# Vision transformer tower with top-4 routed experts and soft-slot experts

A Trainium2 kernel in raw Bass, and a series of changes to it. Each change is traced through the code, then its result is given.

The kernel embeds 576 tokens, runs two attention layers, a routed expert layer of 32 experts plus one shared expert, and a soft-slot expert layer of 2048 slots. Each of the five engines has its own instruction stream, and named semaphores with counted waits order them. The routed experts run as 66 units (33 experts times two token chunks): TensorE fills banks 3 to 6, ScalarE applies `silu`, VectorE forms `act_p`, Pool applies the gate into `act_m`, and ScalarE and VectorE split the result into three bf16 `parts` for the second product. The soft-slot layer keeps its logits in `L`, gathers tokens through `Eb` and `Dp`, turns and multiplies slots pair by pair in banks 0 to 3, and combines them through `CT`. Most SBUF scratch is carved from one tensor, `r1`, whose regions are reused from phase to phase.

## The inputs

The reference program's inputs, by name, type and shape:

~~~text
x: float32 [16, 3, 96, 96]
L0_tok_W: float32 [768, 256]
L0_tok_b: float32 [256]
L0_attn_Wq: float32 [256, 256]
L0_attn_Wk: float32 [256, 256]
L0_attn_Wv: float32 [256, 256]
L0_attn_Wo: float32 [256, 256]
L0_attn_bo: float32 [256]
L0_attn_rel_emb: float32 [32, 16]
L0_ffn_gate_w: bfloat16 [32, 256]
L0_ffn_bias: float32 [32]
L0_ffn_W1: bfloat16 [32, 256, 128]
L0_ffn_W3: bfloat16 [32, 256, 128]
L0_ffn_W2: bfloat16 [32, 128, 256]
L0_ffn_sw1: bfloat16 [128, 256]
L0_ffn_sw3: bfloat16 [128, 256]
L0_ffn_sw2: bfloat16 [256, 128]
L1_attn_w_qkv: float32 [768, 256]
L1_attn_w_out: float32 [256, 256]
L1_attn_b_out: float32 [256]
L1_ffn_phi_w: float32 [2048, 256]
L1_ffn_phi_b: float32 [2048]
L1_ffn_expert_w: float32 [64, 256, 256]
L1_ffn_expert_b: float32 [64, 256]
~~~

## The kernel

This version passes the check below. Parts that the changes do not touch are left out, as marked.

~~~python
from contextlib import ExitStack
import concourse.bass as bass
from concourse import mybir
ALU = mybir.AluOpType
ACT = mybir.ActivationFunctionType
AX = mybir.AxisListType
F32 = mybir.dt.float32
F16 = mybir.dt.float16
BF16 = mybir.dt.bfloat16
U32 = mybir.dt.uint32
I32 = mybir.dt.int32
P = 128
NIMG, SEQ = 16, 36
TOK = NIMG * SEQ
D = 256
KD = D // P
TILES = -(-TOK // P)
TPAD = TILES * P
LAST = TOK - (TILES - 1) * P
HEADS, DH = 16, 16
HH = HEADS // KD
GROUP = NIMG // 2
GT = GROUP * SEQ
SLOT = 64
PAIRS = NIMG // 2
PATCH_K = 768 // P
NEXP, TOPK, CAP = 32, 4, 256
CHUNKS = [(0, 256), (256, TOK - 256)]
SE, SP = 64, 32
NP_ = SE * SP
NPT = NP_ // P
HALF = NP_ // 2
PAIRS_OF_SLOTS = NPT // 2
EPS = 1e-5
TURNED = ((0, 2 * P), (2 * P, TPAD))
SCALE = DH ** -0.5
MOE_W = 2 * KD * P + D
MOE_CHUNK = 3
PARTS = 6
MOE_LAG = 6
GATE_LAG = 3
TURN_AT = 6
BIAS_FIRST = 6
PHI_FIRST = 36
UNITS = 2 * (NEXP + 1)
EW_SLOTS = 32
C_SCALE = 1024.0
W_SCALE = 256.0
SPLIT = ((0, 0), (0, 1), (1, 0))
EW_DMA = 2
BUCKETS = 32
CF = {}
CB = {}
# ... lines 54 to 58 left out
CF_W = _at
# ... lines 60 to 63 left out
CB_W = _at + _at % 2
class Chain:
    def __init__(self, eng, sem):
        self.eng, self.sem, self.n = eng, sem, 0
    def mark(self, ins):
        ins.then_inc(self.sem, 1)
        self.n += 1
        return self.n
    def need(self, n):
        self.eng.wait_ge(self.sem, n)
    def link(self, ins):
        self.need(self.mark(ins))
def build(nc, a, out):
    ctx = ExitStack()
    with ctx:
        def sb(name, shape, dt=F32):
            return ctx.enter_context(nc.sbuf_tensor("sb_" + name, shape, dt))
        def sem(name):
            return ctx.enter_context(nc.semaphore(name))
        bank = [ctx.enter_context(nc.psum_tensor(f"bank{i}", [P, 512], F32)) for i in range(8)]
# ... lines 84 to 89 left out
        tokb = sb("tokb", [P, KD])
        attn_b = sb("attn_b", [P, D])
        route_b = sb("route_b", [P, NEXP])
        relp = sb("relp", [96, HEADS], BF16)
# ... lines 94 to 102 left out
        mv = sb("mv", [P, 8, 2])
        ln = sb("ln", [P, 5, 16])
        ew = sb("ew", [P, EW_SLOTS, KD, D])
        moe_slots = -(-(NEXP + 1) * MOE_W // (2 * KD * D))
# ... lines 107 to 111 left out
        def carve(at, *shape):
            n = 1
            for s in shape:
                n *= s
            v = r1[:, at:at + n]
            assert at + n <= R1, (at, shape)
            if len(shape) > 1:
                names = "abcdef"[:len(shape)]
                v = v.rearrange("p (" + " ".join(names) + ") -> p " + " ".join(names),
                                **{x: s for x, s in zip(names[1:], shape[1:])})
            return v
        patches = carve(0, PATCH_K, TOK)
        tokw = carve(PATCH_K * TOK, PATCH_K, D)
        BD = carve(0, 4, GROUP, HH, SEQ)
# ... lines 126 to 131 left out
        pad1 = at - KD * TPAD - KD * NIMG * SLOT
        S0 = carve(pad1, 3, HEADS, SEQ)
        bias0 = carve(at, HEADS, SEQ); at += HEADS * SEQ
        Pb = carve(at, 2, HEADS // 2, 2, SLOT); at += 2 * HEADS * SLOT
        PT = carve(at, 2, HEADS // 2, 2, SEQ); at += 2 * HEADS * SEQ
        sm0 = carve(at, 3, 3, HEADS); at += 9 * HEADS
        at = low
        Qs = carve(at, 2, 4, GT); at += 8 * GT
        E1 = carve(at, 3, 2, 2, 4, SEQ); at += 12 * 4 * SEQ
        dn1 = xhi[:, 0, 0:8 * SEQ].bitcast(F32).rearrange("p (a b) -> p a b", a=2)
        at = 0
        act_s = carve(at, 2, 320); at += 640
        act_p = carve(at, GATE_LAG + 1, 320); at += (GATE_LAG + 1) * 320
        act_m = carve(at, 3, 320); at += 960
        act_r = carve(at, 2, 320); at += 640
        parts = carve(at, PARTS * 3 * 160).bitcast(BF16).rearrange("p (u j n) -> p u j n", u=PARTS, j=3)
        at += PARTS * 3 * 160
        gbc = carve(at, 3, TOK); at += 3 * TOK
        gT = carve(at, TPAD); at += TPAD
        rsc = carve(at, 8, TILES, NEXP); at += 8 * TILES * NEXP
        rmask = carve(at, TILES * NEXP // 2); at += TILES * NEXP // 2
        rmax = carve(at, TILES, 8); at += 8 * TILES
        ridx = carve(at, TILES, 8); at += 8 * TILES
        req = carve(at, TILES, NEXP, TOPK); at += TILES * NEXP * TOPK
        rsum = carve(at, 2, TILES); at += 2 * TILES
# ... lines 157 to 159 left out
        L = carve(at, TILES, NP_); at += TILES * NP_
        Eb = carve(at, 3, HALF)
        Dp = carve(at + 3 * HALF, 3 * HALF).bitcast(F16).rearrange("p (b j n) -> p b j n", b=3, j=2)
        CT = carve(at, 2 * NPT * P).bitcast(F16).rearrange("p (b j n t) -> p b j n t", b=2, j=2, n=NPT)
# ... lines 164 to 170 left out
        smC = carve(at, TILES, 3, SP); at += 3 * TILES * SP
        Xs = Yt
        AW_SLOTS, PHI_SLOTS, BIAS_SLOTS = 6, NP_ // D, NP_ // (2 * KD * D)
        PARTS_AT = 8
        UPPER_AT = PARTS_AT + PHI_SLOTS
        def slot_floats(e0, e1):
            return ew[:, e0:e1].rearrange("p a b c -> p (a b c)")
# ... lines 178 to 182 left out
        PHI_E = PARTS_AT - BIAS_SLOTS
        UPPER_E = PHI_E + PHI_SLOTS
        AW_E = UPPER_E + EW_SLOTS - UPPER_AT
        PARTS_E = AW_E + AW_SLOTS
        AGAIN = PARTS_E + BIAS_SLOTS + PHI_SLOTS
# ... lines 188 to 193 left out
        def units_below(slot):
            return 2 * -(-(slot - ew_first) * KD * D * 2 // MOE_W)
        gT_dram = nc.dram_tensor("gT_scratch", [NEXP, TOK], F32, kind="Internal").ap()
        S = {}
        def s(name):
            if name not in S:
                S[name] = sem(name)
            return S[name]
# ... lines 202 to 220 left out
        def tiles(t):
            return P if t < TILES - 1 else LAST
        def rows(b, t):
            return bank[b + t // 2][:, (t % 2) * D:(t % 2 + 1) * D]
        def eighth(q):
            return q // 4, slice(q % 4 * 512, (q % 4 + 1) * 512)
        def piece(g, dh):
            return dh * 2 + g
        @block.sync
        def _(sp):
# ... lines 231 to 235 left out
            sp.dma_start(tokb[:, :], a["tok_b"]).then_inc(s("ld_const"), 16)
            sp.dma_start(attn_b[:, :], a["bo0"].partition_broadcast(P)).then_inc(s("ld_const"), 16)
            sp.dma_start(route_b[:, :], a["route_b"].partition_broadcast(P)).then_inc(s("ld_const"), 16)
            sp.dma_start(relf[:, 0, :], a["rel_emb"]).then_inc(s("ld_const"), 16)
# ... lines 240 to 256 left out
            for e in range(NEXP):
                if e >= 3:
                    sp.wait_ge(s("m_ok"), 2 * (e - 1))
                sp.dma_start(gbc[:, e % 3, :], gT_dram[e].partition_broadcast(P)).then_inc(ld_g[e % 3], 16)
            ewd = a["expert_w"].rearrange("n (k p) h -> p n k h", p=P)
            def load_experts(e0, e1):
# ... lines 263 to 268 left out
            def slot_bias(hf):
                for j in range(4):
                    sp.dma_start(ebr[hf][32 * j:32 * j + 32].rearrange("p n d -> p (n d)"),
                                 a["expert_b"][j, hf * NPT // 2 * D:(hf + 1) * NPT // 2 * D]
                                 .partition_broadcast(32)).then_inc(ld_eb[hf], 16)
# ... lines 274 to 276 left out
            load_experts(PHI_E, UPPER_E)
            sp.wait_ge(s("w2_used"), UNITS)
            sp.dma_start(attn_b[:, :], a["bo1"].partition_broadcast(P)).then_inc(s("ld_bo1"), 16)
            load_experts(UPPER_E, AW_E - 4)
            sp.wait_ge(s("rope_ok"), 8)
# ... lines 282 to 300 left out
        def _(pe):
            mm = nc.tensor.matmul
            def proj(b, w, g, dh, src=hT):
                for k in range(KD):
                    m = mm(bank[b][:, 0:GT], aw[:, w, k, dh * P:(dh + 1) * P], src[:, k, g * GT:(g + 1) * GT],
                           start=(k == 0), stop=(k == KD - 1))
                return m
# ... lines 308 to 554 left out
            def gather(u):
                hf, t = u // TILES, u % TILES
                pe.wait_ge(s("dl_ok"), u + 1)
                if u == 0:
                    pe.wait_ge(s("hl_ok"), 1)
                if u == TILES:
                    pe.wait_ge(s("xt_sb"), 4)
                k = tiles(t)
                for n in range(8):
                    for i, j in SPLIT:
                        m = mm(bank[4 + n // 2][:, (n % 2) * D:(n % 2 + 1) * D],
                               Dp[0:k, u % 3, i, n * P:(n + 1) * P], hp[0:k, t, j, :],
                               start=(t == 0 and n % 2 == 0 and i + j == 0), stop=(t == TILES - 1 and i == 1),
                               skip_group_check=True)
                m.then_inc(s("xt_mm"), 1)
            def slots_in(m):
                pe.wait_ge(s("xtan"), 2 * m + 2)
                if m >= 2:
                    pe.wait_ge(s("xtT_sb"), m - 1)
                for i in range(2):
                    for k in range(KD):
                        o = (i * KD + k) * P
                        x = nc.tensor.transpose(bank[m % 2][:, o:o + P], Xs[:, 2 * m + i, k * P:(k + 1) * P], ident)
                x.then_inc(s("xtT_mm"), 1)
            def slots_out(m):
                pe.wait_ge(s("xtT_sb"), m + 1)
                if m >= 2:
                    pe.wait_ge(s("yt_sb"), m - 1)
                for e in range(8 * m, 8 * m + 8, EW_DMA):
                    i = e // EW_DMA
                    pe.wait_ge(ld_ew[i % len(ld_ew)], 16 * (i // len(ld_ew) + 1))
                for i in range(2):
                    for k in range(KD):
                        for j in range(4):
                            x = mm(bank[2 + m % 2][32 * j:32 * j + 32, i * D:(i + 1) * D],
                                   XTt[:, m % 2, i, k, 32 * j:32 * j + 32], expert_at(8 * m + 4 * i + j)[:, 0, k, :],
                                   start=(k == 0), stop=(k == KD - 1), skip_group_check=True)
                x.then_inc(s("yt_mm"), 1)
            def turn_weights(t):
                if t == 0:
                    pe.wait_ge(s("xt_sb"), 8)
                pe.wait_ge(s("nC"), t + 1)
                for b in range(4):
                    if t >= 1:
                        pe.wait_ge(s("ct_lo"), 4 * (t - 1) + b + 1)
                    for q in range(4):
                        n = 4 * b + q
                        m = nc.tensor.transpose(bank[4 + b][:, q * P:(q + 1) * P], L[:, t, n * P:(n + 1) * P], ident)
                    m.then_inc(s("ct_mm"), 1)
            def combine(t):
                pe.wait_ge(s("ct_sb"), 4 * (t + 1))
                pe.wait_ge(s("ct_lo"), 4 * (t + 1))
                if t == 0:
                    pe.wait_ge(s("yh_ok"), 4)
                    pe.wait_ge(s("yl_ok"), 4)
                    pe.wait_ge(s("yt_sb"), PAIRS_OF_SLOTS)
                    pe.wait_ge(s("xtT_sb"), PAIRS_OF_SLOTS)
                if t >= 2:
                    pe.wait_ge(s("y_sb"), t - 1)
# ... lines 614 to 616 left out
                        m = mm(bank[t % 2][0:k, 0:D], CT[:, t % 2, i, n, 0:k], Yp[:, n, j, :],
                               start=(n == 0 and i + j == 0), stop=(n == NPT - 1 and i == 1))
                m.then_inc(s("y_mm"), 1)
            for u in range(2 * TILES + 3):
                if u < 2 * TILES - 1:
                    logits(u)
                if u == 2 * TILES - 2:
                    logits(u + 1)
                if u >= 3:
                    gather(u - 3)
            pe.wait_ge(s("l_sb"), 4 * TILES)
            for m in range(PAIRS_OF_SLOTS + 1):
                if m == TURN_AT:
                    turn_weights(0)
                if m < PAIRS_OF_SLOTS:
                    slots_in(m)
                if m > 0:
                    slots_out(m - 1)
            for t in range(1, TILES + 1):
                if t < TILES:
                    turn_weights(t)
                combine(t - 1)
        @block.scalar
        def _(act):
            A = nc.scalar.activation
            def scaled_copies(to, src):
                for hd in range(HH):
                    m = A(to[:, :, hd, :], src, ACT.Copy, scale=c["head"][:, hd:hd + 1])
                return m
            def values_evac(b, im, signal, first=0):
# ... lines 647 to 651 left out
            roots = [0]
            def std(t0, t1):
                roots[0] += 1
                act.wait_ge(s("var_ok"), roots[0])
                A(ln[:, 1, t0:t1], ln[:, 0, t0:t1], ACT.Sqrt).then_inc(s("std_ok"), 1)
            def high_rows(n):
                for i, (c0, c1) in enumerate(TURNED):
                    act.wait_ge(s("lnT_mm"), 2 * n - 1 + i)
                    for dh in range(KD):
                        A(xhi[:, dh, c0:c1], bank[3 + 2 * i + dh][:, 0:c1 - c0], ACT.Copy).then_inc(s("xhi_ok"), 1)
            def warm(f):
                A(spare[:, 1:2], spare[:, 0:1], f)
            act.wait_ge(s("spare_ok"), 1)
            act.wait_ge(s("ld_const"), 96)
            for i in range(4):
                dh, g = i // 2, i % 2
                act.wait_ge(s("hT_mm"), i + 1)
                A(hT[:, dh, g * GT:(g + 1) * GT], bank[i][:, 0:GT], ACT.Identity,
                  bias=tokb[:, dh:dh + 1]).then_inc(s("hT_sb"), 1)
            for i in range(4):
                dh, g = i // 2, i % 2
# ... lines 673 to 675 left out
                A(pads[:, 0, dh, g * GROUP:(g + 1) * GROUP, 0:SEQ],
                  bank[i][:, 0:GT].rearrange("p (i t) -> p i t", i=GROUP), ACT.Copy, scale=SCALE).then_inc(s("q_sb"), 1)
            for g in range(2):
                act.wait_ge(s("k_mm"), 2 * g + 2)
# ... lines 680 to 705 left out
            def unit(u):
                return u % 2, CHUNKS[u % 2][1]
            def silu(u):
                act.wait_ge(s("ab_mm"), u + 1)
                if u >= 2:
                    act.wait_ge(s("p1_ok"), u - 1)
                A(act_s[:, u % 2, 0:unit(u)[1]], bank[3 + 2 * (u % 2)][:, 0:unit(u)[1]], ACT.Silu)\
                    .then_inc(s("silu_ok"), 1)
            def high(u):
                act.wait_ge(s("m_ok"), u + 1)
                if u >= PARTS:
                    act.wait_ge(s("w2_used"), u - PARTS + 1)
                n = unit(u)[1]
                A(parts[:, u % PARTS, 0, 0:n], act_m[:, u % 3, 0:n], ACT.Copy).then_inc(s("hi_ok"), 1)
            def middle(u):
                act.wait_ge(s("rest_ok"), u + 1)
                n = unit(u)[1]
                A(parts[:, u % PARTS, 1, 0:n], act_r[:, u % 2, 0:n], ACT.Copy).then_inc(s("mid_ok"), 1)
            for u in range(UNITS + GATE_LAG + 1):
                if u < UNITS:
                    silu(u)
                if u == 1:
                    act.wait_ge(s("gT_mm"), 1)
                    A(gT[0:NEXP, 0:4 * P], bank[7][0:NEXP, :], ACT.Copy).then_inc(s("gT_sb"), 1)
                    A(gT[0:NEXP, 4 * P:TPAD], bank[0][0:NEXP, 0:P], ACT.Copy).then_inc(s("gT_sb"), 1)
                if GATE_LAG <= u < UNITS + GATE_LAG:
                    high(u - GATE_LAG)
                if u > GATE_LAG:
                    middle(u - GATE_LAG - 1)
                if u in range(PHI_FIRST, PHI_FIRST + 16, 2):
                    k, o = eighth((u - PHI_FIRST) // 2)
                    if u == PHI_FIRST:
                        act.wait_ge(s("ld_phi"), 32)
                        act.wait_ge(s("w2_used"), units_below(UPPER_AT))
                    A(phip[:, 0, k, o], phi[:, k, o], ACT.Copy, scale=W_SCALE).then_inc(s("phi_hi"), 1)
            std(0, 2)
            std(2, 5)
            warm(ACT.Exp)
            for i, (c0, c1) in enumerate(TURNED):
                act.wait_ge(s("lnT_mm"), 3 + i)
                A(hT[:, 0, c0:c1], bank[3 + 2 * i][:, 0:c1 - c0], ACT.Copy).then_inc(s("lnT_sb"), 1)
            def plain1(u):
                src = Qs[:, 1, u, :].rearrange("p (i t) -> p i t", i=GROUP)
                scaled_copies(BD[:, 2 * u + 1], src).then_inc(s("q1a_ok"), 1)
# ... lines 750 to 766 left out
            for st in range(16):
# ... lines 768 to 770 left out
                for kind in range(2):
                    m = A(E1[:, st % 3, kind].rearrange("p a b c -> p (a b c)"),
                          bank[2 * (st % 2) + kind][:, 0:288], ACT.Exp, scale=SCALE)
                m.then_inc(s("e1_ok"), 1)
            std(0, 2)
            std(2, 5)
            warm(ACT.Exp)
            high_rows(3)
            A(hp[:, :, 0, :], h[:, :, :], ACT.Copy).then_inc(s("hh_ok"), 1)
            def exp_c(t):
                act.wait_ge(s("sC"), t + 1)
                A(L[:, t, :], L[:, t, :], ACT.Exp).then_inc(s("eC"), 1)
            def slots_tanh(n):
                if n % 8 == 0:
                    act.wait_ge(s("xln"), n // 8 + 1)
                A(Xs[:, n, :], Xs[:, n, :], ACT.Tanh, bias=ln[:, 4, n:n + 1], scale=ln[:, 2, n:n + 1])\
                    .then_inc(s("xtan"), 1)
            def slots_turned(m):
                act.wait_ge(s("xtT_mm"), m + 1)
                if m >= 2:
                    act.wait_ge(s("yt_mm"), m - 1)
                A(XTt[:, m % 2].rearrange("p i a b -> p (i a b)"), bank[m % 2][:, :], ACT.Copy)\
                    .then_inc(s("xtT_sb"), 1)
            def slots_high(q):
                act.wait_ge(s("yt_sb"), 2 * q + 2)
                n = slice(4 * (q % 2), 4 * (q % 2) + 4)
                A(Yp[:, 4 * q:4 * q + 4, 0, :], ebr[q // 2][:, n, :], ACT.Copy).then_inc(s("yh_ok"), 1)
            def weights_turned(t):
                for b in range(4):
                    act.wait_ge(s("ct_mm"), 4 * t + b + 1)
                    if t >= 2 and b == 0:
                        act.wait_ge(s("y_mm"), t - 1)
                    A(CT[:, t % 2, 0, 4 * b:4 * b + 4].rearrange("p a b -> p (a b)"), bank[4 + b][:, :],
                      ACT.Copy, scale=C_SCALE).then_inc(s("ct_sb"), 1)
            def logits_out(u):
                hf, t = u // TILES, u % TILES
                for q in range(2):
                    o = hf * HALF + q * 512
                    act.wait_ge(s("l_mm"), 2 * u + q + 1)
                    A(L[:, t, o:o + 512], bank[(2 * u + q) % 4][:, :], ACT.Copy, scale=1.0 / W_SCALE)\
                        .then_inc(s("l_sb"), 1)
            def exp_d(u):
                act.wait_ge(s("sD"), u + 1)
                A(Eb[:, u % 3, :], Eb[:, u % 3, :], ACT.Exp).then_inc(s("eD"), 1)
            def high_d(u):
                act.wait_ge(s("nD"), u + 1)
                if u >= 3:
                    act.wait_ge(s("xt_mm"), u - 2)
                A(Dp[:, u % 3, 0, :], Eb[:, u % 3, :], ACT.Copy, scale=C_SCALE).then_inc(s("dh_ok"), 1)
            for u in range(2 * TILES + 2):
                if u < 2 * TILES:
# ... lines 822 to 824 left out
                if u >= 2:
                    high_d(u - 2)
            for m in range(-1, PAIRS_OF_SLOTS):
                if m >= 0:
                    slots_turned(m)
                if m + 1 < PAIRS_OF_SLOTS:
                    slots_tanh(2 * m + 2)
                    slots_tanh(2 * m + 3)
# ... lines 833 to 836 left out
                if m == 4:
                    slots_high(1)
                if m == TURN_AT - 1:
                    weights_turned(0)
            exp_c(2)
# ... lines 842 to 850 left out
        def _(dve):
            V = nc.vector
            ch = Chain(dve, s("dve_chain"))
            link = ch.link
            def layernorm(signal, counts, groups, k_last):
                for b0, b1 in groups:
                    for b in range(b0, b1):
                        dve.wait_ge(s(signal), counts[b])
                        w, k = (2, P) if b < 2 else (1, k_last)
                        link(V.tensor_tensor(
                            h[0:k, 2 * b:2 * b + w, :], bank[b][0:k, 0:w * D].rearrange("p (t d) -> p t d", t=w),
                            h[0:k, 2 * b:2 * b + w, :], ALU.add))
                        for t in range(2 * b, 2 * b + w):
                            m = V.bn_stats(stats[:, t, :], h[:, t, :])
                    link(m)
                    normed(2 * b0, min(2 * b1, TILES), "ln_ok")
            roots = [0]
            def normed(t0, t1, signal):
                for t in range(t0, t1):
                    m = V.bn_aggr(mv[:, t, :], stats[:, t, :])
                link(m)
                roots[0] += 1
                V.tensor_scalar(ln[:, 0, t0:t1], mv[:, t0:t1, 1], EPS, None, ALU.add).then_inc(s("var_ok"), 1)
                dve.wait_ge(s("std_ok"), roots[0])
                link(V.reciprocal(ln[:, 2, t0:t1], ln[:, 1, t0:t1]))
# ... lines 876 to 879 left out
            def turned(n):
                for i, (c0, c1) in enumerate(TURNED):
                    dve.wait_ge(s("lnT_mm"), 2 * n - 1 + i)
                    V.tensor_copy(hT[:, 1, c0:c1], bank[4 + 2 * i][:, 0:c1 - c0]).then_inc(s("lnT_sb"), 1)
            high_count = [0]
            def low_rows():
                for i, (c0, c1) in enumerate(TURNED):
                    for dh in range(KD):
                        high_count[0] += 1
                        dve.wait_ge(s("xhi_ok"), high_count[0])
                        V.tensor_tensor(xlo[:, dh, c0:c1], bank[3 + 2 * i + dh][:, 0:c1 - c0], xhi[:, dh, c0:c1],
                                        ALU.subtract).then_inc(s("lnT_sb"), 1)
            def newton_step(t0, t1):
                v, y, x = ln[:, 0, t0:t1], ln[:, 2, t0:t1], ln[:, 3, t0:t1]
                link(V.tensor_tensor(x, y, y, ALU.mult))
                link(V.scalar_tensor_tensor(x, x, -0.5, v, ALU.mult, ALU.mult))
                link(V.scalar_tensor_tensor(y, x, 1.5, y, ALU.add, ALU.mult))
# ... lines 897 to 902 left out
            def expand(to, src):
                return V.tensor_tensor(to, src.unsqueeze(2).broadcast_to([P, GROUP, HH, SEQ]),
                                       c["head"].unsqueeze(1).unsqueeze(3).broadcast_to([P, GROUP, HH, SEQ]),
                                       ALU.mult)
# ... lines 907 to 924 left out
            for i in range(3):
                dve.wait_ge(s("h_tr"), i + 1)
                w = 2 if i < 2 else 1
                V.tensor_tensor(h[:, 2 * i:2 * i + w, :],
                                bank[4 + i % 2][:, 0:w * D].rearrange("p (t d) -> p t d", t=w),
                                attn_b[:, :].unsqueeze(1).broadcast_to([P, w, D]), ALU.add).then_inc(s("h_res"), 1)
            dve.wait_ge(s("hT_mm"), 4)
            for g in range(2):
# ... lines 933 to 935 left out
            def add0(i):
# ... lines 937 to 939 left out
                for dh in range(KD):
                    m = V.tensor_tensor(S0[:, i % 3, 8 * dh:8 * dh + 8, :],
                                        bank[2 * (i % 2) + dh][:, 0:288].rearrange("p (h k) -> p h k", h=8),
                                        bias0[:, 8 * dh:8 * dh + 8, :], ALU.add)
                m.then_inc(s("sc_free"), 1)
                dve.wait_ge(s("sc_free"), i + 1)
                V.tensor_reduce(sm0[:, i % 3, 0, :], S0[:, i % 3], AX.X, ALU.max).then_inc(s("mx_ok"), 1)
            def sum0(i):
                dve.wait_ge(s("exp_ok"), i + 1)
                link(V.tensor_reduce(sm0[:, i % 3, 1, :], S0[:, i % 3], AX.X, ALU.add))
                V.reciprocal(sm0[:, i % 3, 2, :], sm0[:, i % 3, 1, :]).then_inc(s("rs_ok"), 1)
            def out0(i):
                dve.wait_ge(s("av_mm"), i + 1)
                V.tensor_copy(oT[:, :, 2 * i * SEQ:2 * (i + 1) * SEQ],
                              bank[6 + i % 2][:, 0:4 * SEQ].rearrange("p (a b) -> p a b", a=KD)).then_inc(s("oT_ok"), 1)
# ... lines 955 to 969 left out
            link(V.tensor_tensor(rsc[:, 2], rsc[:, 1], route_b[:, :].unsqueeze(1).broadcast_to([P, TILES, NEXP]),
                                 ALU.add))
            for t in range(TILES):
                m = V.max(rmax[:, t, :], rsc[:, 2, t, :])
# ... lines 974 to 977 left out
            link(V.tensor_tensor(req, c["iota"].unsqueeze(1).unsqueeze(3).broadcast_to([P, TILES, NEXP, TOPK]),
                                 ridx[:, :, 0:TOPK].bitcast(U32).unsqueeze(2).broadcast_to([P, TILES, NEXP, TOPK]),
                                 ALU.is_equal))
            link(V.tensor_reduce(rsc[:, 3], req, AX.X, ALU.add))
            V.tensor_copy(maskb, rsc[:, 3]).then_inc(s("mask_ok"), 1)
            link(V.tensor_tensor(rsc[:, 4], rsc[:, 1], rsc[:, 3], ALU.mult))
            link(V.tensor_reduce(rsum[:, 0, :], rsc[:, 4], AX.X, ALU.add))
            link(V.tensor_scalar(rsum[:, 0, :], rsum[:, 0, :], 1e-12, None, ALU.max))
            link(V.reciprocal(rsum[:, 1, :], rsum[:, 0, :]))
            link(V.tensor_tensor(rsc[:, 4], rsc[:, 4], rsum[:, 1, :].unsqueeze(2).broadcast_to([P, TILES, NEXP]),
                                 ALU.mult))
            dve.wait_ge(s("pos_mm"), 1)
            link(V.tensor_scalar(rsc[:, 6], bank[7][:, 0:TILES * NEXP].rearrange("p (t e) -> p t e", t=TILES),
                                 float(CAP), None, ALU.is_lt))
            V.tensor_tensor(rsc[:, 5], rsc[:, 4], rsc[:, 6], ALU.mult).then_inc(s("g_ok"), 1)
            def product(u):
                n = CHUNKS[u % 2][1]
                dve.wait_ge(s("silu_ok"), u + 1)
                if u > GATE_LAG:
                    dve.wait_ge(s("m_ok"), u - GATE_LAG)
                V.tensor_tensor(act_p[:, u % (GATE_LAG + 1), 0:n], bank[4 + 2 * (u % 2)][:, 0:n], act_s[:, u % 2, 0:n],
                                ALU.mult).then_inc(s("p1_ok"), 1)
            def rest(u):
                n = CHUNKS[u % 2][1]
                dve.wait_ge(s("hi_ok"), u + 1)
                V.tensor_tensor(act_r[:, u % 2, 0:n], act_m[:, u % 3, 0:n], parts[:, u % PARTS, 0, 0:n],
                                ALU.subtract).then_inc(s("rest_ok"), 1)
            def low_part(u):
                n = CHUNKS[u % 2][1]
                dve.wait_ge(s("mid_ok"), u + 1)
                V.tensor_tensor(parts[:, u % PARTS, 2, 0:n], act_r[:, u % 2, 0:n], parts[:, u % PARTS, 1, 0:n],
                                ALU.subtract).then_inc(s("parts_ok"), 1)
            def split_phi(u):
                if u in range(PHI_FIRST + 1, PHI_FIRST + 17, 2):
                    q = (u - PHI_FIRST) // 2
                    k, o = eighth(q)
                    dve.wait_ge(s("phi_hi"), q + 1)
                    V.scalar_tensor_tensor(phip[:, 1, k, o], phi[:, k, o], W_SCALE, phip[:, 0, k, o], ALU.mult,
                                           ALU.subtract).then_inc(s("phi_lo"), 1)
                step = u - BIAS_FIRST
                if 0 <= step < 28:
                    step, o = step % 7, slice(step // 7 * 512, (step // 7 + 1) * 512)
                    rows = slice(*((0, 96), (0, 96), (0, 96), (32, 64), (64, 96), (64, 96), (64, 96))[step])
                    b, part = phib[rows, o], phib3[rows, o]
                    if u == BIAS_FIRST:
                        dve.wait_ge(s("ld_phib"), 16)
                    if step == 0:
                        link(V.tensor_scalar(b, b, W_SCALE / 32, None, ALU.mult))
                    elif step in (2, 5):
                        link(V.tensor_tensor(b, b, part, ALU.subtract))
                    elif step < 6:
                        link(V.tensor_copy(part, b))
                    else:
                        V.tensor_copy(part, b).then_inc(s("phib_ok"), 1)
            for u in range(UNITS + GATE_LAG + 1):
                if u < UNITS:
                    product(u)
                if u > GATE_LAG:
                    low_part(u - GATE_LAG - 1)
                if GATE_LAG <= u < UNITS + GATE_LAG:
                    rest(u - GATE_LAG)
                split_phi(u)
            layernorm("w2_used", (UNITS - 1, UNITS, UNITS), ((0, 1), (1, 3)), LAST)
            turned(2)
            swap = [i ^ 1 for i in range(32)]
            def by_image(v):
                return v.rearrange("p (i t) -> p i t", i=GROUP)
            for n in range(8):
                g, dh = n % 2, (n // 2) % 2
                dve.wait_ge(s("qk_act"), n + 1)
                if n < 4:
                    src, to = by_image(Qs[:, 1, 2 * g + dh, :]), by_image(Qs[:, 0, 2 * g + dh, :])
                else:
# ... lines 1051 to 1056 left out
                link(V.tensor_tensor(swapped, swapped, c["sin"].unsqueeze(1).broadcast_to([P, GROUP, SEQ]), ALU.mult))
                V.tensor_tensor(to, turned_x, swapped, ALU.add).then_inc(s("rope_ok"), 1)
            dve.wait_ge(s("zero_ok"), 6)
            for j in range(4):
                dve.wait_ge(s("v1_mm"), j + 1)
                values_evac(j, 1, "v1_d", 4)
            def plain1(u):
                dve.wait_ge(s("s1_mm"), 4 * (u - 1))
                expand(BD[:, 2 * (u % 2) + 1], Qs[:, 1, u, :].rearrange("p (i t) -> p i t", i=GROUP))\
                    .then_inc(s("q1d_ok"), 1)
            def out1(st):
                u, j = st // 4, st % 4
                g, dh = u // 2, u % 2
                dve.wait_ge(s("av1_mm"), st + 1)
                link(V.reciprocal(dn1[:, st % 2, :], bank[5 + 2 * (st % 2)][:, 0:2 * SEQ]))
                o = (g * GROUP + 2 * j) * SEQ
                V.tensor_tensor(oT[:, dh, o:o + 2 * SEQ], bank[4 + 2 * (st % 2)][:, 0:2 * SEQ], dn1[:, st % 2, :],
                                ALU.mult).then_inc(s("o1_ok"), 1)
            for st in range(17):
                if st >= 1:
                    out1(st - 1)
                if st in (4, 8):
                    plain1(st // 4 + 1)
            dve.wait_ge(s("ld_bo1"), 16)
            for t in range(TILES):
                m = V.tensor_tensor(h[:, t, :], h[:, t, :], attn_b[:, :], ALU.add)
            link(m)
            layernorm("wo1_mm", (2, 4, 5), ((0, 1), (1, 3)), P)
            low_rows()
            def max_c(t, hf):
                V.tensor_reduce(smC[:, t, 2 * hf, :],
                                L[:, t, hf * HALF:(hf + 1) * HALF].rearrange("p (n s) -> p s n", s=SP), AX.X,
                                ALU.max).then_inc(s("pC"), 1)
                if hf:
                    dve.wait_ge(s("pC"), TILES + t + 1)
                    V.tensor_tensor(smC[:, t, 0, :], smC[:, t, 0, :], smC[:, t, 2, :], ALU.max).then_inc(s("mC"), 1)
            def sum_c(t):
                dve.wait_ge(s("eC"), t + 1)
                link(V.tensor_reduce(smC[:, t, 1, :], L[:, t, :].rearrange("p (n s) -> p s n", s=SP), AX.X,
                                     ALU.add))
                return ch.mark(V.reciprocal(smC[:, t, 1, :], smC[:, t, 1, :]))
            def norm_c(t, summed):
                ch.need(summed)
                V.tensor_tensor(L[:, t, :].rearrange("p (n s) -> p n s", s=SP),
                                L[:, t, :].rearrange("p (n s) -> p n s", s=SP),
                                smC[:, t, 1, :].unsqueeze(1).broadcast_to([P, SE, SP]),
                                ALU.mult).then_inc(s("nC"), 1)
# ... lines 1104 to 1109 left out
            def sum_d(u):
# ... lines 1111 to 1113 left out
                link(V.tensor_reduce(smD[:, u % 2, 1, :], Eb[:, u % 3].rearrange("p (n s) -> p n s", s=SP), AX.X,
                                     ALU.add))
                V.reciprocal(smD[:, u % 2, 1, :], smD[:, u % 2, 1, :]).then_inc(s("rD"), 1)
            def low_d(u):
                dve.wait_ge(s("dh_ok"), u + 1)
                V.scalar_tensor_tensor(Dp[:, u % 3, 1, :], Eb[:, u % 3, :], C_SCALE, Dp[:, u % 3, 0, :], ALU.mult,
                                       ALU.subtract).then_inc(s("dl_ok"), 1)
            def slots_clip(hf):
                dve.wait_ge(s("xt_mm"), TILES * (hf + 1))
                for b in range(4):
                    V.tensor_scalar(Xs[:, 8 * hf + 2 * b:8 * hf + 2 * b + 2, :],
                                    bank[4 + b][:, :].rearrange("p (n d) -> p n d", n=2), -33000.0 * C_SCALE, 65000.0 * C_SCALE,
                                    ALU.max, ALU.min).then_inc(s("xt_sb"), 1)
            def slots_stats(n0, n1):
                dve.wait_ge(s("xt_sb"), 4 * (n0 // 8 + 1))
                for n in range(n0, n1):
                    m = V.bn_stats(stats[:, n % 8, :], Xs[:, n, :])
                return ch.mark(m)
            def slots_variance(hf, last):
                ch.need(last)
                for n in range(8):
                    m = V.bn_aggr(mv[:, n, :], stats[:, n, :])
                link(m)
                link(V.tensor_scalar(ln[:, 0, 8 * hf:8 * hf + 8], mv[:, 0:8, 1], EPS * C_SCALE ** 2, None, ALU.add))
            def slots_norm(hf):
                o = slice(8 * hf, 8 * hf + 8)
                guess = ln[:, 2, o].bitcast(I32)
                link(V.tensor_scalar(guess, ln[:, 0, o].bitcast(I32), 1, None, ALU.logical_shift_right))
                link(V.tensor_scalar(guess, guess, -1, 0x5F3759DF, ALU.mult, ALU.add))
                for _ in range(3):
                    newton_step(8 * hf, 8 * hf + 8)
                V.scalar_tensor_tensor(ln[:, 4, o], mv[:, 0:8, 0], -1.0, ln[:, 2, o], ALU.mult, ALU.mult)\
                    .then_inc(s("xln"), 1)
            def slots_out(m):
                hf = m // 4
                dve.wait_ge(s("yt_mm"), m + 1)
                if m % 4 == 0:
                    dve.wait_ge(ld_eb[hf], 64)
                b = ebr[hf][:, 2 * (m % 4):2 * (m % 4) + 2, :].rearrange("p n d -> p (n d)")
                V.tensor_tensor(b, bank[2 + m % 2][:, :], b, ALU.add).then_inc(s("yt_sb"), 1)
            for u in range(2 * TILES + 2):
                if u == TILES + 3:
                    slots_clip(0)
                if u < 2 * TILES:
                    max_d(u)
                if 1 <= u <= 2 * TILES:
                    sum_d(u - 1)
                if u >= 2:
                    low_d(u - 2)
                if u < 2 * TILES - 2:
                    max_c(u % TILES, u // TILES)
                if u == 2 * TILES:
                    last = slots_stats(0, 8)
            slots_variance(0, last)
            slots_norm(0)
            max_c(TILES - 2, 1)
            max_c(TILES - 1, 1)
            def weights_low(t):
                for b in range(4):
                    dve.wait_ge(s("ct_sb"), 4 * t + b + 1)
                    n = slice(4 * b, 4 * b + 4)
                    V.scalar_tensor_tensor(CT[:, t % 2, 1, n].rearrange("p a b -> p (a b)"), bank[4 + b][:, :],
                                           C_SCALE, CT[:, t % 2, 0, n].rearrange("p a b -> p (a b)"), ALU.mult,
                                           ALU.subtract).then_inc(s("ct_lo"), 1)
            slots_clip(1)
            last = slots_stats(8, 16)
            for m in range(PAIRS_OF_SLOTS):
                slots_out(m)
                if m == 0:
                    slots_variance(1, last)
                    slots_norm(1)
                if m in (1, 3):
                    summed = sum_c(m // 2)
                if m in (2, 4):
                    norm_c(m // 2 - 1, summed)
                if m == TURN_AT - 1:
                    weights_low(0)
            norm_c(2, sum_c(2))
            for t in range(TILES):
                k = tiles(t)
                if t + 1 < TILES:
                    weights_low(t + 1)
                if t + 3 < TILES:
                    norm_c(t + 3, sum_c(t + 3))
                dve.wait_ge(s("y_mm"), t + 1)
                V.scalar_tensor_tensor(h[0:k, t, :], bank[t % 2][0:k, 0:D], 1.0 / C_SCALE, h[0:k, t, :], ALU.mult,
                                       ALU.add).then_inc(s("y_sb"), 1)
                dve.wait_ge(s("y_sb"), t + 1)
                m = V.bn_stats(stats[:, t, :], h[:, t, :])
# ... lines 1203 to 1208 left out
        def _(pool):
            G = nc.gpsimd
# ... lines 1211 to 1220 left out
            def bcast(v):
                return v.unsqueeze(2).broadcast_to([P, HEADS, SEQ])
# ... lines 1223 to 1229 left out
                if i < PAIRS:
                    pool.wait_ge(s("mx_ok"), i + 1)
                    G.tensor_tensor(S0[:, i % 3], S0[:, i % 3], bcast(sm0[:, i % 3, 0, :]), ALU.subtract)\
                        .then_inc(s("sub_ok"), 1)
                if i >= 1:
                    norm0(i - 1)
            for u in range(UNITS):
                e, (t0, n) = u // 2, CHUNKS[u % 2]
                pool.wait_ge(s("p1_ok"), u + 1)
                if u >= 3:
                    pool.wait_ge(s("rest_ok"), u - 2)
                if e == 0:
                    G.tensor_copy(act_m[:, u % 3, 0:n], act_p[:, u % (GATE_LAG + 1), 0:n]).then_inc(s("m_ok"), 1)
                    continue
                pool.wait_ge(ld_g[(e - 1) % 3], 16 * ((e - 1) // 3 + 1))
                G.tensor_tensor(act_m[:, u % 3, 0:n], act_p[:, u % (GATE_LAG + 1), 0:n], gbc[:, (e - 1) % 3, t0:t0 + n],
                                ALU.mult).then_inc(s("m_ok"), 1)
            pool.wait_ge(s("w2_used"), UNITS)
            G.memset(pads[:, :, :, :, SEQ:SLOT], 0.0).then_inc(s("zero_ok"), 1)
            G.memset(xTi[:, :, :, SEQ:SLOT], 0.0)
            G.memset(Vbd[:, :, :, :], 0.0).then_inc(s("zero_ok"), 1)
            for dh in range(KD):
                pool.wait_ge(s("lnT_sb"), 8)
                G.tensor_copy(xTi[:, dh, :, 0:SEQ], hT[:, dh, 0:TOK].rearrange("p (i t) -> p i t", i=NIMG))\
                    .then_inc(s("x1i"), 1)
            def rotated1(u):
                if u >= 2:
                    pool.wait_ge(s("s1_mm"), 4 * (u - 1))
# ... lines 1258 to 1271 left out
            def by_expert(v):
                return v.rearrange("p (n s) -> p n s", s=SP)
# ... lines 1274 to 1281 left out
            def norm_d(u):
                pool.wait_ge(s("rD"), u + 1)
                G.tensor_tensor(by_expert(Eb[:, u % 3]), by_expert(Eb[:, u % 3]),
                                smD[:, u % 2, 1, :].unsqueeze(2).broadcast_to([P, HALF // SP, SP]),
                                ALU.mult).then_inc(s("nD"), 1)
# ... lines 1287 to 1308 left out
def vit_tower(nc, *args):
    build(nc, dict(zip(NAMES, args[:-1])), args[-1])
NAMES = ["patches", "tok_w", "tok_b", "wq0", "wk0", "wv0", "wo0", "bo0", "rel_emb", "gate_w", "route_b", "moe_w",
# ... lines 1312 to 1315 left out
    def f(n):
        return cf[:, CF[n][0]:CF[n][0] + CF[n][1]]
    def b(n):
        return cb[:, CB[n][0]:CB[n][0] + CB[n][1]]
# ... lines 1320 to 1343 left out
def kernel(**inputs):
# ... lines 1345 to 1351 left out
    def expert(w1, w3, w2):
        n = w1.shape[0]
        up = [w.reshape(n, KD, P, P).transpose(0, 2, 1, 3).reshape(n, P, KD * P) for w in (w1, w3)]
        return _np.concatenate(up + [w2], axis=2)
# ... lines 1356 to 1376 left out
    for name in NAMES:
        v = _np.ascontiguousarray(host[name])
        arrays[f"in_{name}_dram"] = v
        args.append(nc.dram_tensor(f"in_{name}_dram", v.shape, _mybir.dt.from_np(v.dtype), kind="ExternalInput").ap())
    out = nc.dram_tensor("out_0_dram", (TOK, D), _mybir.dt.float32, kind="ExternalOutput").ap()
# ... lines 1382 to 1385 left out
~~~

## The check

Each version is built for the chip and then run in the instruction-level simulator with its race detector on. The run must end, and the outputs must be finite and agree with the reference within bounds. A version can fail by a data race (a PSUM bank conflict among them), a semaphore race, a deadlock, NaN or inf, wrong values, a read of memory that it has not written, or a refusal by the build. The simulator fills memory that was never written with NaN and refuses most reads of bytes that still belong to an earlier tile.

## Change 1, to the kernel above

This one passes the check and is taken as given; some later changes start from it.

~~~diff
--- before.py
+++ after.py
@@ -36,9 +36,8 @@
 SCALE = DH ** -0.5
 MOE_W = 2 * KD * P + D
 MOE_CHUNK = 3
-PARTS = 6
-MOE_LAG = 6
-GATE_LAG = 3
+PARTS = 4
+MOE_LAG = 4
 TURN_AT = 6
 BIAS_FIRST = 6
 PHI_FIRST = 36
@@ -141,7 +140,7 @@
         dn1 = xhi[:, 0, 0:8 * SEQ].bitcast(F32).rearrange("p (a b) -> p a b", a=2)
         at = 0
         act_s = carve(at, 2, 320); at += 640
-        act_p = carve(at, GATE_LAG + 1, 320); at += (GATE_LAG + 1) * 320
+        act_p = carve(at, 2, 320); at += 640
         act_m = carve(at, 3, 320); at += 960
         act_r = carve(at, 2, 320); at += 640
         parts = carve(at, PARTS * 3 * 160).bitcast(BF16).rearrange("p (u j n) -> p u j n", u=PARTS, j=3)
@@ -721,17 +720,17 @@
                 act.wait_ge(s("rest_ok"), u + 1)
                 n = unit(u)[1]
                 A(parts[:, u % PARTS, 1, 0:n], act_r[:, u % 2, 0:n], ACT.Copy).then_inc(s("mid_ok"), 1)
-            for u in range(UNITS + GATE_LAG + 1):
+            for u in range(UNITS + 2):
                 if u < UNITS:
                     silu(u)
                 if u == 1:
                     act.wait_ge(s("gT_mm"), 1)
                     A(gT[0:NEXP, 0:4 * P], bank[7][0:NEXP, :], ACT.Copy).then_inc(s("gT_sb"), 1)
                     A(gT[0:NEXP, 4 * P:TPAD], bank[0][0:NEXP, 0:P], ACT.Copy).then_inc(s("gT_sb"), 1)
-                if GATE_LAG <= u < UNITS + GATE_LAG:
-                    high(u - GATE_LAG)
-                if u > GATE_LAG:
-                    middle(u - GATE_LAG - 1)
+                if 1 <= u <= UNITS:
+                    high(u - 1)
+                if u >= 2:
+                    middle(u - 2)
                 if u in range(PHI_FIRST, PHI_FIRST + 16, 2):
                     k, o = eighth((u - PHI_FIRST) // 2)
                     if u == PHI_FIRST:
@@ -993,9 +992,9 @@
             def product(u):
                 n = CHUNKS[u % 2][1]
                 dve.wait_ge(s("silu_ok"), u + 1)
-                if u > GATE_LAG:
-                    dve.wait_ge(s("m_ok"), u - GATE_LAG)
-                V.tensor_tensor(act_p[:, u % (GATE_LAG + 1), 0:n], bank[4 + 2 * (u % 2)][:, 0:n], act_s[:, u % 2, 0:n],
+                if u >= 2:
+                    dve.wait_ge(s("m_ok"), u - 1)
+                V.tensor_tensor(act_p[:, u % 2, 0:n], bank[4 + 2 * (u % 2)][:, 0:n], act_s[:, u % 2, 0:n],
                                 ALU.mult).then_inc(s("p1_ok"), 1)
             def rest(u):
                 n = CHUNKS[u % 2][1]
@@ -1029,13 +1028,13 @@
                         link(V.tensor_copy(part, b))
                     else:
                         V.tensor_copy(part, b).then_inc(s("phib_ok"), 1)
-            for u in range(UNITS + GATE_LAG + 1):
+            for u in range(UNITS + 2):
                 if u < UNITS:
                     product(u)
-                if u > GATE_LAG:
-                    low_part(u - GATE_LAG - 1)
-                if GATE_LAG <= u < UNITS + GATE_LAG:
-                    rest(u - GATE_LAG)
+                if u >= 2:
+                    low_part(u - 2)
+                if 1 <= u <= UNITS:
+                    rest(u - 1)
                 split_phi(u)
             layernorm("w2_used", (UNITS - 1, UNITS, UNITS), ((0, 1), (1, 3)), LAST)
             turned(2)
@@ -1176,16 +1175,14 @@
                                            C_SCALE, CT[:, t % 2, 0, n].rearrange("p a b -> p (a b)"), ALU.mult,
                                            ALU.subtract).then_inc(s("ct_lo"), 1)
             slots_clip(1)
-            last = slots_stats(8, 16)
+            slots_variance(1, slots_stats(8, 16))
+            slots_norm(1)
             for m in range(PAIRS_OF_SLOTS):
                 slots_out(m)
-                if m == 0:
-                    slots_variance(1, last)
-                    slots_norm(1)
-                if m in (1, 3):
-                    summed = sum_c(m // 2)
-                if m in (2, 4):
-                    norm_c(m // 2 - 1, summed)
+                if m in (0, 3):
+                    summed = sum_c(m // 3)
+                if m in (1, 4):
+                    norm_c(m // 3, summed)
                 if m == TURN_AT - 1:
                     weights_low(0)
             norm_c(2, sum_c(2))
@@ -1239,10 +1236,10 @@
                 if u >= 3:
                     pool.wait_ge(s("rest_ok"), u - 2)
                 if e == 0:
-                    G.tensor_copy(act_m[:, u % 3, 0:n], act_p[:, u % (GATE_LAG + 1), 0:n]).then_inc(s("m_ok"), 1)
+                    G.tensor_copy(act_m[:, u % 3, 0:n], act_p[:, u % 2, 0:n]).then_inc(s("m_ok"), 1)
                     continue
                 pool.wait_ge(ld_g[(e - 1) % 3], 16 * ((e - 1) // 3 + 1))
-                G.tensor_tensor(act_m[:, u % 3, 0:n], act_p[:, u % (GATE_LAG + 1), 0:n], gbc[:, (e - 1) % 3, t0:t0 + n],
+                G.tensor_tensor(act_m[:, u % 3, 0:n], act_p[:, u % 2, 0:n], gbc[:, (e - 1) % 3, t0:t0 + n],
                                 ALU.mult).then_inc(s("m_ok"), 1)
             pool.wait_ge(s("w2_used"), UNITS)
             G.memset(pads[:, :, :, :, SEQ:SLOT], 0.0).then_inc(s("zero_ok"), 1)
~~~

## Change 2, on top of change 1

~~~diff
--- before.py
+++ after.py
@@ -1165,8 +1165,6 @@
                     last = slots_stats(0, 8)
             slots_variance(0, last)
             slots_norm(0)
-            max_c(TILES - 2, 1)
-            max_c(TILES - 1, 1)
             def weights_low(t):
                 for b in range(4):
                     dve.wait_ge(s("ct_sb"), 4 * t + b + 1)
@@ -1175,16 +1173,23 @@
                                            C_SCALE, CT[:, t % 2, 0, n].rearrange("p a b -> p (a b)"), ALU.mult,
                                            ALU.subtract).then_inc(s("ct_lo"), 1)
             slots_clip(1)
-            slots_variance(1, slots_stats(8, 16))
-            slots_norm(1)
-            for m in range(PAIRS_OF_SLOTS):
+            for m in range(PAIRS_OF_SLOTS // 2):
                 slots_out(m)
-                if m in (0, 3):
-                    summed = sum_c(m // 3)
-                if m in (1, 4):
-                    norm_c(m // 3, summed)
-                if m == TURN_AT - 1:
-                    weights_low(0)
+                if m < 2:
+                    last = slots_stats(8 + 4 * m, 12 + 4 * m)
+                if m == 1:
+                    slots_variance(1, last)
+                if m == 2:
+                    slots_norm(1)
+            summed = sum_c(0)
+            slots_out(4)
+            norm_c(0, summed)
+            slots_out(5)
+            summed = sum_c(1)
+            slots_out(6)
+            weights_low(0)
+            slots_out(7)
+            norm_c(1, summed)
             norm_c(2, sum_c(2))
             for t in range(TILES):
                 k = tiles(t)
~~~

The change deletes the `max_c` calls after `slots_norm(0)` and re-interleaves `slots_out`, the second half's statistics, `sum_c`, `norm_c` and `weights_low(0)` on VectorE. Two things are to be checked: whether `max_c` still covers both halves of every tile, so that `pC` and `mC` reach their awaited counts, and whether `slots_out`, `norm_c(0)` and `weights_low(0)` form no circular wait with `turn_weights(0)`.

`TILES` is 5, so `if u < 2 * TILES - 2:` admits u from 0 to 7. `max_c(u % TILES, u // TILES)` covers the lower half of all five tiles and the upper half of tiles 0, 1 and 2 only; the two deleted calls held the rest. `pC` ends at 8, and `mC`, signalled only under `if hf:`, ends at 3.

The maximum of tile 3 is complete only with the fourth `mC`, so the subtraction that awaits it never runs and `sC` stays at 3. `exp_c(3)` asks for `sC` 4 and stops ScalarE's in-order queue. In VectorE's closing loop, t = 0 first calls `weights_low(1)`, which needs `ct_sb` 5 from ScalarE, and then `norm_c(t + 3, sum_c(t + 3))`, which needs `eC` 4 from that same `exp_c(3)`. VectorE has no `max_c` left to issue, so nothing can raise `mC`.

The new interleaving closes no circle of its own. `turn_weights(0)` follows TensorE's `slots_out(4)` and needs `nC` 1, which `norm_c(0, summed)` gives before VectorE's `slots_out(5)`. `weights_low(0)` comes later still. The missing maxima alone stop the kernel.

Verdict: it deadlocks.

Result: the version deadlocked.

~~~text
DeadlockException: Deadlock detected!
simulate(): machine quiescent with 23 timeline(s) still parked — deadlock:
  core 0 I-233: parked on SemWait { wait: SyncWait { sync_type: semaphore, id: 251, ant_name: Some("fin_ok"), wait_mode: sem_ge_imm, wait_value: Some(1), wait_reg: None }, receive_overhead_ns: 0 }
  core 0 I-3099: parked on SemWait { wait: SyncWait { sync_type: semaphore, id: 235, ant_name: Some("yl_ok"), wait_mode: sem_ge_imm, wait_value: Some(4), wait_reg: None }, receive_overhead_ns: 12 }
  core 0 I-4337: parked on SemWait { wait: SyncWait { sync_type: semaphore, id: 226, ant_name: Some("sC"), wait_mode: sem_ge_imm, wait_value: Some(4), wait_reg: None }, receive_overhead_ns: 8 }
[cut]
~~~

## Change 3, to the kernel above

~~~diff
--- before.py
+++ after.py
@@ -728,10 +728,10 @@
                     act.wait_ge(s("gT_mm"), 1)
                     A(gT[0:NEXP, 0:4 * P], bank[7][0:NEXP, :], ACT.Copy).then_inc(s("gT_sb"), 1)
                     A(gT[0:NEXP, 4 * P:TPAD], bank[0][0:NEXP, 0:P], ACT.Copy).then_inc(s("gT_sb"), 1)
-                if GATE_LAG <= u < UNITS + GATE_LAG:
-                    high(u - GATE_LAG)
-                if u > GATE_LAG:
-                    middle(u - GATE_LAG - 1)
+                if 1 <= u <= UNITS:
+                    high(u - 1)
+                if u >= 2:
+                    middle(u - 2)
                 if u in range(PHI_FIRST, PHI_FIRST + 16, 2):
                     k, o = eighth((u - PHI_FIRST) // 2)
                     if u == PHI_FIRST:
~~~

The change makes ScalarE call `high(u - 1)` and `middle(u - 2)` in its expert loop, leaving that loop's length and VectorE's lags as they were. Two things are to be checked: whether the `rest_ok` that `middle(u - 2)` awaits can arrive before ScalarE issues its next `silu`, and whether `middle` is called only for units whose `rest_ok` VectorE signals.

`middle(u)` waits for `rest_ok` u + 1. At ScalarE's u = 2 the body is `silu(2)`, `high(1)`, `middle(0)`, so `middle(0)` asks for `rest_ok` 1. VectorE still guards `rest` with `GATE_LAG <= u`, and `GATE_LAG` is 3, so `rest(0)` is issued at its u = 3, after `product(3)`. `product(3)` waits for `silu_ok` 4, the signal of `silu(3)`. ScalarE issues `silu(3)` only at u = 3, behind `middle(0)`; the Trainium skill's page on PSUM states that ScalarE and VectorE queues are strict FIFO.

The circle is therefore closed: `middle(0)` waits for `rest(0)`, `rest(0)` stands behind `product(3)`, `product(3)` waits for `silu(3)`, and `silu(3)` stands behind `middle(0)`. `silu_ok` remains at 3 and `rest_ok` at 0.

The second place holds another fault. ScalarE's loop runs to u = 69, so `middle(u - 2)` reaches units 66 and 67 and asks for `rest_ok` 67 and 68, while VectorE signals 66. The circle at u = 2 is met first, and the kernel stops there.

Verdict: it deadlocks.

Result: the version deadlocked.

~~~text
DeadlockException: Deadlock detected!
simulate(): machine quiescent with 24 timeline(s) still parked — deadlock:
  core 0 I-102: parked on SemWait { wait: SyncWait { sync_type: semaphore, id: 193, ant_name: Some("m_ok"), wait_mode: sem_ge_imm, wait_value: Some(4), wait_reg: None }, receive_overhead_ns: 0 }
  core 0 I-3539: parked on SemWait { wait: SyncWait { sync_type: semaphore, id: 195, ant_name: Some("rest_ok"), wait_mode: sem_ge_imm, wait_value: Some(1), wait_reg: None }, receive_overhead_ns: 8 }
  core 0 I-3541: parked on DeviceAcquire { device: Engine { engine: Activation, component: WAIT_STAGE }, role: OTHER, parts: DeviceParts { mask: 65535, mode: 0 } }
[cut]
~~~

## Change 4, on top of change 1

~~~diff
--- before.py
+++ after.py
@@ -625,7 +625,7 @@
                     gather(u - 3)
             pe.wait_ge(s("l_sb"), 4 * TILES)
             for m in range(PAIRS_OF_SLOTS + 1):
-                if m == TURN_AT:
+                if m == PAIRS_OF_SLOTS - 1:
                     turn_weights(0)
                 if m < PAIRS_OF_SLOTS:
                     slots_in(m)
~~~

The change makes TensorE call `turn_weights(0)` one iteration later, at `m == PAIRS_OF_SLOTS - 1`, and leaves `weights_turned(0)` and `weights_low(0)` in place. Two things are to be checked: whether TensorE can reach that iteration on the `xtan`, `xtT_sb` and `yt_sb` counts signalled before those two functions wait, and whether banks 4 to 7 and `L` tile 0 are ready for the transposes there.

`PAIRS_OF_SLOTS` is 8, so `turn_weights(0)` now stands at m = 7, ahead of `slots_in(7)`. At m = 6 TensorE needs `xtan` 14 and `xtT_sb` 5 for `slots_in(6)`, then `xtT_sb` 6 and `yt_sb` 4 for `slots_out(5)`. ScalarE's m = 5 iteration issues `slots_turned(5)`, `slots_tanh(12)` and `slots_tanh(13)` before `weights_turned(0)`, which gives `xtT_sb` 6 and `xtan` 14. VectorE calls `slots_out(5)` before `weights_low(0)`; it needs `yt_mm` 6, which TensorE's m = 6 supplies. So both waiting functions sit behind signals already given. After the transposes, ScalarE's m = 6 raises `xtan` to 16 and `xtT_sb` to 7, and `yt_sb` is already 6, enough for `slots_out(6)` and `slots_out(7)`.

Banks 4 to 7 last held gathered slots. `pe.wait_ge(s("xt_sb"), 8)` waits until both `slots_clip` calls have read all four banks. `slots_in` and `slots_out` use banks 0 to 3. `L` tile 0 is final once `norm_c(0)` signals `nC` 1; VectorE issues it at its m = 1, and `turn_weights(0)` waits for that count.

Verdict: it passes the check.

Result: the version passed the check.

## Change 5, to the kernel above

~~~diff
--- before.py
+++ after.py
@@ -721,7 +721,7 @@
                 act.wait_ge(s("rest_ok"), u + 1)
                 n = unit(u)[1]
                 A(parts[:, u % PARTS, 1, 0:n], act_r[:, u % 2, 0:n], ACT.Copy).then_inc(s("mid_ok"), 1)
-            for u in range(UNITS + GATE_LAG + 1):
+            for u in range(UNITS + 2):
                 if u < UNITS:
                     silu(u)
                 if u == 1:
@@ -993,9 +993,9 @@
             def product(u):
                 n = CHUNKS[u % 2][1]
                 dve.wait_ge(s("silu_ok"), u + 1)
-                if u > GATE_LAG:
-                    dve.wait_ge(s("m_ok"), u - GATE_LAG)
-                V.tensor_tensor(act_p[:, u % (GATE_LAG + 1), 0:n], bank[4 + 2 * (u % 2)][:, 0:n], act_s[:, u % 2, 0:n],
+                if u >= 2:
+                    dve.wait_ge(s("m_ok"), u - 1)
+                V.tensor_tensor(act_p[:, u % 2, 0:n], bank[4 + 2 * (u % 2)][:, 0:n], act_s[:, u % 2, 0:n],
                                 ALU.mult).then_inc(s("p1_ok"), 1)
             def rest(u):
                 n = CHUNKS[u % 2][1]
@@ -1029,13 +1029,13 @@
                         link(V.tensor_copy(part, b))
                     else:
                         V.tensor_copy(part, b).then_inc(s("phib_ok"), 1)
-            for u in range(UNITS + GATE_LAG + 1):
+            for u in range(UNITS + 2):
                 if u < UNITS:
                     product(u)
-                if u > GATE_LAG:
-                    low_part(u - GATE_LAG - 1)
-                if GATE_LAG <= u < UNITS + GATE_LAG:
-                    rest(u - GATE_LAG)
+                if u >= 2:
+                    low_part(u - 2)
+                if 1 <= u <= UNITS:
+                    rest(u - 1)
                 split_phi(u)
             layernorm("w2_used", (UNITS - 1, UNITS, UNITS), ((0, 1), (1, 3)), LAST)
             turned(2)
@@ -1077,10 +1077,11 @@
                     out1(st - 1)
                 if st in (4, 8):
                     plain1(st // 4 + 1)
-            dve.wait_ge(s("ld_bo1"), 16)
-            for t in range(TILES):
-                m = V.tensor_tensor(h[:, t, :], h[:, t, :], attn_b[:, :], ALU.add)
-            link(m)
+                if st in range(6, 6 + TILES):
+                    if st == 6:
+                        dve.wait_ge(s("ld_bo1"), 16)
+                    biased = ch.mark(V.tensor_tensor(h[:, st - 6, :], h[:, st - 6, :], attn_b[:, :], ALU.add))
+            ch.need(biased)
             layernorm("wo1_mm", (2, 4, 5), ((0, 1), (1, 3)), P)
             low_rows()
             def max_c(t, hf):
@@ -1239,10 +1240,10 @@
                 if u >= 3:
                     pool.wait_ge(s("rest_ok"), u - 2)
                 if e == 0:
-                    G.tensor_copy(act_m[:, u % 3, 0:n], act_p[:, u % (GATE_LAG + 1), 0:n]).then_inc(s("m_ok"), 1)
+                    G.tensor_copy(act_m[:, u % 3, 0:n], act_p[:, u % 2, 0:n]).then_inc(s("m_ok"), 1)
                     continue
                 pool.wait_ge(ld_g[(e - 1) % 3], 16 * ((e - 1) // 3 + 1))
-                G.tensor_tensor(act_m[:, u % 3, 0:n], act_p[:, u % (GATE_LAG + 1), 0:n], gbc[:, (e - 1) % 3, t0:t0 + n],
+                G.tensor_tensor(act_m[:, u % 3, 0:n], act_p[:, u % 2, 0:n], gbc[:, (e - 1) % 3, t0:t0 + n],
                                 ALU.mult).then_inc(s("m_ok"), 1)
             pool.wait_ge(s("w2_used"), UNITS)
             G.memset(pads[:, :, :, :, SEQ:SLOT], 0.0).then_inc(s("zero_ok"), 1)
~~~

The change shortens the ScalarE and VectorE expert loops, calls `rest` and `low_part` earlier, uses two `act_p` slots, and spreads the `attn_b` additions over the second attention's steps. Two things are to be checked: whether ScalarE's loop issues the `high` and `middle` that every `rest` and `low_part` awaits, and whether each addition into `h` follows `ld_bo1` and completes before `layernorm` reads it.

`UNITS` is 2 × 33 = 66. ScalarE's loop is now `range(UNITS + 2)`, so u ends at 67, but its body still calls `high(u - GATE_LAG)` and `middle(u - GATE_LAG - 1)` with `GATE_LAG` 3. The last calls are `high(64)` and `middle(63)`: `hi_ok` ends at 65 and `mid_ok` at 64. VectorE's u = 65 is served, with `low_part(63)` on `mid_ok` 64 and `rest(64)` on `hi_ok` 65. At u = 66, `low_part(64)` waits for `mid_ok` 65, which no remaining ScalarE instruction gives.

`parts_ok` therefore stays at 64, and the second product of unit 64 cannot start. ScalarE has left its loop for `std(0, 2)`, which waits for a `var_ok` from `layernorm("w2_used", ...)`, and that call stands behind `low_part(64)` on VectorE. Pool and the bias load wait for `w2_used` 66.

The additions into `h` are ordered: `ld_bo1` is awaited at st = 6 before the first, and `ch.need(biased)` precedes `layernorm`. VectorE never reaches them, because the expert loop has already stopped.

Verdict: it deadlocks.

Result: the version deadlocked.

~~~text
DeadlockException: Deadlock detected!
simulate(): machine quiescent with 73 timeline(s) still parked — deadlock:
  core 0 I-169: parked on SemWait { wait: SyncWait { sync_type: semaphore, id: 198, ant_name: Some("w2_used"), wait_mode: sem_ge_imm, wait_value: Some(66), wait_reg: None }, receive_overhead_ns: 0 }
  core 0 I-1944: parked on DeviceAcquire { device: Engine { engine: PE, component: WAIT_STAGE }, role: OTHER, parts: DeviceParts { mask: 65535, mode: 0 } }
  core 0 I-1944: parked on SemWait { wait: SyncWait { sync_type: semaphore, id: 197, ant_name: Some("parts_ok"), wait_mode: sem_ge_imm, wait_value: Some(65), wait_reg: None }, receive_overhead_ns: 29 }
  core 0 I-1945: parked on DeviceAcquire { device: Engine { engine: PE, component: WAIT_STAGE }, role: OTHER, parts: DeviceParts { mask: 65535, mode: 0 } }
[cut]
~~~

## Change 6, on top of change 1

~~~diff
--- before.py
+++ after.py
@@ -782,7 +782,8 @@
             def slots_tanh(n):
                 if n % 8 == 0:
                     act.wait_ge(s("xln"), n // 8 + 1)
-                A(Xs[:, n, :], Xs[:, n, :], ACT.Tanh, bias=ln[:, 4, n:n + 1], scale=ln[:, 2, n:n + 1])\
+                i = n % 8
+                A(Xs[:, n, :], Xs[:, n, :], ACT.Tanh, bias=ln[:, 4, i:i + 1], scale=ln[:, 2, i:i + 1])\
                     .then_inc(s("xtan"), 1)
             def slots_turned(m):
                 act.wait_ge(s("xtT_mm"), m + 1)
~~~

The change makes `slots_tanh(n)` take its bias and scale from columns `n % 8` of `ln[:, 4]` and `ln[:, 2]` instead of columns `n`. Two things are to be checked: whether the columns read for each slot are those in which `slots_norm` put that slot's values, and whether the wait on `xln` orders those reads after the writes they depend on.

`slots_norm(hf)` sets `o = slice(8 * hf, 8 * hf + 8)` and writes the inverse deviation to `ln[:, 2, o]` and the negated scaled mean to `ln[:, 4, o]`. Slots 0 to 7 therefore have columns 0 to 7, and slots 8 to 15 have columns 8 to 15. `ln` holds 16 columns per row, so both halves stand side by side. With `i = n % 8`, `slots_tanh(8)` reads column 0, `slots_tanh(9)` column 1, and so on to `slots_tanh(15)`, which reads column 7. Each of these eight slot groups is normalised with the mean and deviation of the group eight below it, which come from other gathered rows.

The waits hold. For n = 8 ScalarE waits for `xln` 2, and columns 0 to 7 were finished at `xln` 1. In `ln`, `slots_variance(1, ...)` and `slots_norm(1)` write only columns 8 to 15, so nothing overwrites the columns read. There is no race and no unwritten read; the correct values in columns 8 to 15 never reach `Tanh`. Half of the `Xs` groups enter `Tanh` wrongly normalised, and their expert outputs reach every token through `combine`.

Verdict: it gives wrong values.

Result: the version gave wrong values.

~~~text
output 0 (16, 36, 256): relative error 4.404e-02 (under 2e-2 is asked for); farthest at (14, 17, 154): 2.420374631881714 for 2.577073335647583
~~~
